# A change to a kernel

A Trainium2 kernel in raw Bass. Each change is traced through the code before it is run; then its result is given, and at the end why.

## The inputs

From the reference program:

~~~python
kernel_name = 'mk_gnn_resnorm_d1_gnn_r8_6ab0a4'
_drawn_inputs = setup_inputs
def setup_inputs(seed: int=0):
    np.random.seed(seed)
    _w = jnp.asarray
    def _rec_inputs():
        import jax
        import jax.numpy as jnp
        _gk = jax.random.key(seed)
        x = -0.0005121 + 1.001 * jax.random.normal(jax.random.fold_in(_gk, 1), (6250, 64), jnp.float32)
        src = jax.random.randint(jax.random.fold_in(_gk, 2), (200000,), 0, 6250, jnp.int32)
        dst = jax.random.randint(jax.random.fold_in(_gk, 3), (200000,), 0, 6250, jnp.int32)
        _o = jnp.argsort(dst, stable=True)
        src = src[_o]
        dst = dst[_o]
        return (x, src, dst)
    x, src, dst = _rec_inputs()
    def _L0_gnn_setup():
        import jax, jax.numpy as jnp
        import numpy as np
        N_NODES = 6250
        N_EDGES = 100000
        IN_CH = 64
        HID = 128
        OUT_CH = 64
        BN_EPS = 1e-05
        key = jax.random.key(seed)
        k = jax.random.split(key, 6)
        x = jax.random.normal(k[0], (N_NODES, IN_CH), dtype=jnp.float32)
        edge_index = jax.random.randint(k[1], (2, N_EDGES), 0, N_NODES, dtype=jnp.int64)
        gamma = jnp.ones((IN_CH,), dtype=jnp.float32)
        beta = jnp.zeros((IN_CH,), dtype=jnp.float32)
        W1 = jax.random.normal(k[2], (2 * IN_CH, HID), dtype=jnp.float32) * 0.05
        b1 = jnp.zeros((HID,), dtype=jnp.float32)
        W2 = jax.random.normal(k[3], (HID, OUT_CH), dtype=jnp.float32) * 0.05
        b2 = jnp.zeros((OUT_CH,), dtype=jnp.float32)
        return {'x': x, 'edge_index': edge_index, 'gamma': gamma, 'beta': beta, 'W1': W1, 'b1': b1, 'W2': W2, 'b2': b2}
    _L0_gnn_all = _L0_gnn_setup()
    _L0_gnn_in = {k: v for k, v in _L0_gnn_all.items() if k in ('gamma', 'beta', 'W1', 'b1', 'W2', 'b2')}
    del _L0_gnn_all
    return {'x': x, 'src': src, 'dst': dst, 'L0_gnn_gamma': _L0_gnn_in['gamma'], 'L0_gnn_beta': _L0_gnn_in['beta'], 'L0_gnn_W1': _L0_gnn_in['W1'], 'L0_gnn_b1': _L0_gnn_in['b1'], 'L0_gnn_W2': _L0_gnn_in['W2'], 'L0_gnn_b2': _L0_gnn_in['b2']}
def setup_inputs(seed=0):
    import zlib
    import numpy as np
    out = dict(_drawn_inputs(seed))
    spreads = {'L0_gnn_gamma': (1.0, 0.2),
     'L0_gnn_beta': (0.0, 0.504),
     'L0_gnn_b1': (0.0, 0.1),
     'L0_gnn_b2': (0.0, 0.1)}
    factors = {}
    for name, (base, spread) in spreads.items():
        noise = np.random.default_rng([zlib.crc32(name.encode()), seed]).standard_normal(out[name].shape)
        drawn = base * np.exp(spread * noise) if base else spread * noise
        out[name] = jnp.asarray(drawn.astype(out[name].dtype))
    for name, factor in factors.items():
        out[name] = (out[name] * factor).astype(out[name].dtype)
    return out
~~~

## The kernel

This version passes the check below. Parts that the changes do not touch are left out, as marked.

~~~python
import concourse.bass as bass
import concourse.mybir as mybir
import numpy as np
from contextlib import ExitStack
def edge_conv_program(nc, x, src, dst, gamma, beta, W1, b1, W2, b2, out):
    f32, i32, bf16 = mybir.dt.float32, mybir.dt.int32, mybir.dt.bfloat16
    ALU, ACT, AX = mybir.AluOpType, mybir.ActivationFunctionType, mybir.AxisListType
    P = 128
    N, C = x.shape
    E = src.shape[0]
    HID = W1.shape[1]
    C1 = C + 1
    TG = 4
    GE = TG * P
    WI = 2
    WE = WI * GE
    SL = 42
    NPC = 3
    SR = SL * NPC
    WB = 7
    NI = -(-E // (2 * WE)) * WI
    NW = -(-(NI // WI) // WB) * WB
    NI = NW * WI
    S = NW * WE
    BASE = (0, E - S)
    TILES = S // P
    SB = 112
    NB = TILES // SB
    PN, TN = P, -(-N // P)
    LR = N - (PN - 1) * TN
    XG = -(-TN // TG)
    TH = -(-TN // 2)
    AG = -(-TH // TG)
    AU = 2 * AG - (TN % 2 if TH % TG == 1 else 0)
    AS = 4
    NOH = 14
    AHEAD = 5
    PICKED = 28
    REST = 8
    NX = 12
    NXB = 8
    NS = 4
    LB = NW - WB
    GROUPS = [(w, w + WB) for w in range(0, LB, WB)] + [(LB, NW - 2), (NW - 2, NW - 1), (NW - 1, NW)]
    ROWS = 64 + SL
    SCALE = -(2.0 ** 112)
    EPS = 1e-5
    FAR = 1.0e6
    GT = -(-E // P)
    ND = 6
    assert C == 64 and HID == P and S <= E < 2 * S and TILES == NB * SB and 0 < LR < TN and PN * TN <= N + SL and TN == 2 * TH - 1 and NW <= P
    assert E - S >= 1 and 2 * S - E >= GE and SB % TG == 0
    total = PICKED * TN
    picked, fill, tiles = [], [], 0
    for k in range(NI):
        if tiles == (len(picked) + 1) * TN:
            picked.append(k + 1)
        want = total * max(k - 1, 0) // (NI - REST) - tiles
        fill.append(max(0, min(want, 9, (len(picked) + 1) * TN - tiles, total - tiles)))
        tiles += fill[k]
    ahead = [min(total, max(sum(fill[0:k + 1]) + AHEAD if k else 0, min(k, 2) * NOH // 2)) for k in range(NI + 1)]
    gathered = [k for k in range(NI) if k not in picked]
    ends = {w1 * WI + 2: (n, w0 % WB, w0 % WB + w1 - w0) for n, (w0, w1) in enumerate(GROUPS)}
    LAST = NI - 3
    first_step = [0] + [k + 1 for k in picked]
    assert len(picked) == PICKED and tiles == total and picked[-1] < LAST and GROUPS[-3][1] * WI + 2 == NI - 2
    assert all(ahead[k] - NOH <= sum(fill[0:k]) for k in range(NI + 1)) and all(fill[k] == 0 for k in range(2))
    def wide_rows(k):
        return k in gathered and gathered.index(k) >= NX
    def wide_slot(i):
        return (i + NX // 2) % NXB
    taken = [k for k in range(NI) if not wide_rows(k)]
    def sides(k):
        return 1 if k == 0 else 2
    def landed(g):
        return 16 * TG * sides(gathered[g])
    def wide_landed(i):
        return 16 * TG * 2 * (i // NXB + 1)
    keys_dram = nc.dram_tensor("keys_dram", [NW, 2 * WE], bf16, kind="Internal").ap()
    reset_dram = nc.dram_tensor("reset_dram", [NW, 2 * WE], bf16, kind="Internal").ap()
    a_dram = nc.dram_tensor("a_dram", [N + SL, NPC, HID], bf16, kind="Internal").ap()
    b_dram = nc.dram_tensor("b_dram", [P * TN, HID], f32, kind="Internal").ap()
    xp_dram = nc.dram_tensor("xp_dram", [N + SL, C], f32, kind="Internal").ap()
    ctx = ExitStack()
    with ctx:
        def sb(name, shape, dt=f32):
            return ctx.enter_context(nc.sbuf_tensor(name, shape, dt))
        def pb(name, shape, dt=f32):
            return ctx.enter_context(nc.psum_tensor(name, shape, dt))
        def sem(name):
            return ctx.enter_context(nc.semaphore(name))
        ident = sb("ident", [P, P])
        ones = sb("ones", [P, P])
        eps_col = sb("eps_col", [P, 1])
        part_col = sb("part_col", [P, 1])
        upper = sb("upper", [P, 1])
        slot0 = sb("slot0", [P, 1])
        slot_row = sb("slot_row", [P, SL])
        slot_rep = sb("slot_rep", [1, SR])
        slot_key = sb("slot_key", [P, 1])
        zeros = sb("zeros", [P, NPC * HID], bf16)
        zeros_f = sb("zeros_f", [P, C])
        src_t = sb("src_t", [P, 2 * NB * P], i32)
        src_ix = sb("src_ix", [P, NB, SB, 2], i32)
        dst_r = sb("dst_r", [NW, 2, WE + 2], i32)
        win_key = sb("win_key", [NW, 2])
        win_pick = sb("win_pick", [NW, 2])
        step_t = sb("step_t", [P, 2, WE + 1])
        order_col = sb("order_col", [NW, 1])
        last_key = sb("last_key", [P, NI, TG, 2])
        first_a = sb("first_a", [1, 2, NW + 1], i32)
        first_o = sb("first_o", [1, 2, NW + 1], i32)
        first_f = sb("first_f", [1, 2, NW + 1])
        span = sb("span", [1, 2, NW])
        order = sb("order", [1, 8])
        in_order = sb("in_order", [1, 1], i32)
        tail_ix = sb("tail_ix", [P, WB], i32)
        tail_f = sb("tail_f", [P, WB])
        tail_far = sb("tail_far", [P, WB])
        xtab = sb("xtab", [P, TN, NPC, C], bf16)
        late = sb("late", [P, 2 * TH * C])
        part = sb("part", [P, C])
        part_sq = sb("part_sq", [P, C])
        w_a = sb("w_a", [P, HID])
        w_b = sb("w_b", [P, HID])
        w_ab = sb("w_ab", [P, HID])
        w_xs = sb("w_xs", [P, HID])
        w2 = sb("w2", [HID, C])
        b1c = sb("b1c", [HID, 1])
        bias1 = sb("bias1", [HID, 1])
        b2b = sb("b2b", [P, C])
        gam = sb("gam", [P, 1])
        bet = sb("bet", [P, 1])
        bn = sb("bn", [P, 6])
        oh = sb("oh", [P, NOH, 2 * GE], bf16)
        node0 = sb("node0", [P, 1])
        minus_key = sb("minus_key", [P, 1])
        xb = sb("xb", [P, NXB, TG, 2, HID])
        kb = sb("kb", [P, NS, 2 * WE], bf16)
        rb = sb("rb", [P, NS, WE], bf16)
        aw = sb("aw", [SR, NS, 2, HID], bf16)
        hid = sb("hid", [HID, 2, 2, GE])
        runmax = sb("runmax", [P, 2, GE])
        xwin = sb("xwin", [ROWS, WB, C])
        bias2 = sb("bias2", [ROWS, WB, C])
        y = sb("y", [ROWS, WB, C])
        norm = sb("norm", [ROWS, 5, WB])
        best = sb("best", [P, 1 + N])
        pair_ix = sb("pair_ix", [P, 2], i32)
        dst_row = sb("dst_row", [1, P], i32)
        col_row = sb("col_row", [1, P], i32)
        msg = sb("msg", [C1, P])
        acc = sb("acc", [P, C1])
        xblk = sb("xblk", [P, C])
        cen_sq = sb("cen_sq", [P, C])
        nrm = sb("nrm", [P, 5])
        yblk = sb("yblk", [P, C])
        src_tv = src_t[:, :].rearrange("p (h b e) -> p h b e", h=2, b=NB)
        src_b = src_t[0:PN, 0:2 * GE]
        xn = late[:, :].rearrange("p (t c) -> p t c", c=C)
        xn_v = late[:, :].rearrange("p (q a) -> p q a", q=TH)
        xf = late[0:C, 0:2 * P]
        node_key = best[0:PN, 0:GE].bitcast(bf16)
        xg = best[:, GE:3 * GE].rearrange("p (u e) -> p u e", u=2)
        onehot = best[0:SR, 3 * GE:5 * GE].bitcast(bf16).rearrange("p (u h e) -> p u h e", u=2, h=2)
        pick = best[:, 5 * GE:5 * GE + 2 * TG * 2 * SL].rearrange("p (u n s) -> p u n s", u=2, s=SL)
        xp = best[:, 7 * GE:9 * GE].rearrange("p (h e) -> p h e", h=2)
        a_st = oh[:, :, :].rearrange("p n e -> p (n e)")[:, 0:2 * AS * TG * NPC * HID]\
            .rearrange("p (s t h w c) -> p s t h w c", s=AS, t=TG, h=2, w=NPC)
        rows = best[:, 10 * GE:10 * GE + 2 * TG * 2 * C1].rearrange("p (u n c) -> p u n c", u=2, c=C1)
        xs = xb[:, :, :, :, :].rearrange("p u t h c -> p (u t h c)").rearrange("p (u t h c) -> p u t h c", t=TG, h=2, c=C)
        a_slots = oh[:, :, :].rearrange("p n e -> p (n e)").bitcast(f32)[:, 0:AS * TG * NPC * HID]\
            .rearrange("p (s e) -> p s e", s=AS)
        b_st = [xb[:, NX // 2 + g, :, :, :] for g in range(2)] + \
            [a_slots[:, g, 0:TG * 2 * HID].rearrange("p (t h c) -> p t h c", t=TG, h=2) for g in (3, 0, 1, 2)] + [xb[:, NX // 2, :, :, :]]
        pair = xs[:, 0, 0, :, :]
        down = best[0:NW, 7 * GE:7 * GE + WE + 1].bitcast(bf16).rearrange("p (h e) -> p h e", h=2)
        a_rows = a_st[:, :, :, :, :, :].rearrange("p s t h w c -> p s (t h) (w c)")
        keys = hid[0:NW, 0, :, :].rearrange("p h e -> p (h e)").bitcast(bf16).rearrange("p (h e) -> p h e", h=2)
        reset = hid[0:NW, 1, :, :].rearrange("p h e -> p (h e)").bitcast(bf16).rearrange("p (h e) -> p h e", h=2)
        step = step_t[0:NW, :, :]
        sums = step_t[:, :, :].rearrange("p h e -> p (h e)")[0:ROWS, 0:WB * C].rearrange("p (w c) -> p w c", c=C)
        res, cen = part[:, :], part_sq[:, :]
        xt = best[:, 0:TH * PN]
        xt_v = xt.rearrange("p (q e) -> p q e", e=PN)
        fold = best[:, TH * PN:TH * PN + P]
        stat = best[:, TH * PN + P:TH * PN + P + 16]
        squares = kb[:, :, :].rearrange("p s e -> p (s e)").bitcast(f32)[:, 0:TH * PN]
        src_f = rb[:, :, :].rearrange("p s e -> p (s e)").bitcast(f32)[0:SB, 0:2 * NB * P]\
            .rearrange("p (h b e) -> p h b e", h=2, b=NB)
        last_r = best[0:NW, 8 * GE:8 * GE + 2 * WE].rearrange("p (h e) -> p h e", h=2)
        ps_x = pb("ps_x", [P, GE])
        ps_h = pb("ps_h", [HID, 2, GE])
        ps_mr = pb("ps_mr", [P, GE])
        ps_acc = pb("ps_acc", [P, GE])
        ps_g = pb("ps_g", [P, 2, GE])
        ps_k = pb("ps_k", [P, GE])
        acc_v = ps_acc[0:ROWS, 0:WB * C1].rearrange("p (w c) -> p w c", c=C1)
        slots_ps = ps_acc[:, GE - SL:GE]
        slots_v = slots_ps.rearrange("p (a n) -> p a n", a=1).to_broadcast([P, TG * 2, SL])
        ps_xt = [ps_x, ps_k]
        ps_a = [ps_x, ps_mr, ps_k, ps_g[:, 1, :]]
        ps_order = ps_acc[0:1, 0:1]
        node_keys_ps = ps_k[0:PN, :].bitcast(bf16)
        ps_sum = ps_g[:, 0, 0:1]
        ps_var = ps_g[:, 0, 1:2]
        ps_bias = ps_g[:, 0, 2:3]
        ps_slot = ps_mr[0:SR, 0:1]
        ps_tail = ps_mr[0:ROWS, 0:WB + 1]
        last_keys_ps = ps_acc[:, 0:TG * NW]
        ps_src = [ps_h[:, 0, :], ps_h[:, 1, :]]
        X_PARTS = [(0, 3 * TG), (3 * TG, TH)]
        SRC_GROUPS = [(1, 3), (3, 5), (5, NB)]
        LAST_GROUPS = [(i, h) for i in range(WI) for h in range(2)]
        consts_ready, ones_ready, zeros_ready = sem("consts_ready"), sem("ones_ready"), sem("zeros_ready")
        cols_ready = sem("cols_ready")
        x_hi, x_rest, x_mid, x_lo = sem("x_hi"), sem("x_rest"), sem("x_mid"), sem("x_lo")
        src_first, src_in, dst_in = sem("src_first"), sem("src_in"), sem("dst_in")
        x_in = [sem(f"x_in{n}") for n in range(2)]
        fold_sum_ready, warm, x_pads_ready, xt_pads_ready = sem("fold_sum_ready"), sem("warm"), sem("x_pads_ready"), sem("xt_pads_ready")
        win_in, par_in = sem("win_in"), sem("par_in")
        pads_ready = sem("pads_ready")
        src_f_ready, src_ps, src_ix_ready = sem("src_f_ready"), sem("src_ps"), sem("src_ix_ready")
        xt_ps, xt_sb = sem("xt_ps"), sem("xt_sb")
        part_ready, sum_ps, mean_ready, sq_ready, var_ps = sem("part_ready"), sem("sum_ps"), sem("mean_ready"), sem("sq_ready"), sem("var_ps")
        std_in, std_ready, fold_ready, bias_ps, weights_ready = sem("std_in"), sem("std_ready"), sem("fold_ready"), sem("bias_ps"), sem("weights_ready")
        keys_ready, reset_ready, step_ready = sem("keys_ready"), sem("reset_ready"), sem("step_ready")
        last_r_ready, last_ps, last_ready = sem("last_r_ready"), sem("last_ps"), sem("last_ready")
        order_ready, order_ps, flag_ready = sem("order_ready"), sem("order_ps"), sem("flag_ready")
        slot_ps, slot_key_ready = sem("slot_ps"), sem("slot_key_ready")
        firsts_ready, tail_ps, tail_ready = sem("firsts_ready"), sem("tail_ps"), sem("tail_ready")
        a_ps, a_hi, a_rest, a_mid, a_lo = sem("a_ps"), sem("a_hi"), sem("a_rest"), sem("a_mid"), sem("a_lo")
        a_out = [sem(f"a_out{s}") for s in range(AS)]
        b_ps, b_even, b_odd, b_first, b_out = sem("b_ps"), sem("b_even"), sem("b_odd"), sem("b_first"), sem("b_out")
        keys_out, xp_out = sem("keys_out"), sem("xp_out")
        dve_step = sem("dve_step")
        rows_in = [sem(f"rows_in{u}") for u in range(NX)]
        wide_in = [sem(f"wide_in{u}") for u in range(NXB)]
        wide_ps = sem("wide_ps")
        key_in = [sem(f"key_in{s}") for s in range(NS)]
        rst_in = [sem(f"rst_in{s}") for s in range(NS)]
        aw_in = [sem(f"aw_in{s}") for s in range(NS)]
        xwin_in = sem("xwin_in")
        src_b_in, node_key_ready, node_ps = sem("src_b_in"), sem("node_key_ready"), sem("node_ps")
        oh_ready, segment_ps = sem("oh_ready"), sem("segment_ps")
        distance, onehot_ready, pick_ready = sem("distance"), sem("onehot_ready"), sem("pick_ready")
        x_ps, x_sb = sem("x_ps"), sem("x_sb")
        hid_ps, hid_sb = sem("hid_ps"), sem("hid_sb")
        msg_ps, turn_ps, run_ready = sem("msg_ps"), sem("turn_ps"), sem("run_ready")
        rows_sb = sem("rows_sb")
        acc_ps, added = sem("acc_ps"), sem("added")
        end_step, end_sq, end_std, xwin_used = sem("end_step"), sem("end_sq"), sem("end_std"), sem("xwin_used")
        y_ready, y_out, tail_out = sem("y_ready"), sem("y_out"), sem("tail_out")
        g_in, g_pair_in, g_x_ps, g_x_sb = sem("g_in"), sem("g_pair_in"), sem("g_x_ps"), sem("g_x_sb")
        g_hid_ps, g_hid_sb, g_msg_ps, g_msg = sem("g_hid_ps"), sem("g_hid_sb"), sem("g_msg_ps"), sem("g_msg")
        g_col, g_merged, g_block, g_acc_ps, g_acc_sb = sem("g_col"), sem("g_merged"), sem("g_block"), sem("g_acc_ps"), sem("g_acc_sb")
        g_step, g_sq, g_std, g_x_in, g_y, g_out = sem("g_step"), sem("g_sq"), sem("g_std"), sem("g_x_in"), sem("g_y"), sem("g_out")
        block = ctx.enter_context(nc.Block())
        def overlapped(ap, start, rows_, width, stride):
            return bass.AP(tensor=ap.tensor, offset=start, ap=[[stride, rows_], [1, width]])
        def unit_tiles(u):
            return min(TG, (TN + 1 - u % 2) // 2 - u // 2 * TG)
        def node_blocks(eng, body):
            with eng.Fori(0, N // P) as b:
                body(b, b * P)
            if N % P:
                body(N // P, N - P)
        def edge_tiles(eng, body):
            with eng.Fori(0, E // P) as i:
                body(i, i * P)
            if E % P:
                body(E // P, E - P)
        @block.sync
        def _(sp):
            for h in range(2):
                tiles = src[BASE[h]:BASE[h] + S].rearrange("(b q e) -> q b e", q=SB, e=P)
                sp.dma_start(src_tv[0:SB, h, 0, :], tiles[:, 0, :]).then_inc(src_first, 16)
            nodes = x[0:(PN - 1) * TN, :].rearrange("(p t) c -> p t c", t=TN)
            rest = x[(PN - 1) * TN:N, :].rearrange("(p t) c -> p t c", p=1)
            for n, (q0, q1) in enumerate(X_PARTS):
                t0, t1 = 2 * q0, min(2 * q1, TN)
                if n == 1:
                    sp.wait_ge(x_pads_ready, 2)
                for p0, p1 in ((0, 112), (112, PN - 1)):
                    sp.dma_start(xn[p0:p1, t0:t1, :], nodes[p0:p1, t0:t1, :]).then_inc(x_in[n], 16)
                sp.dma_start(xn[PN - 1:PN, t0:min(t1, LR), :], rest[:, t0:min(t1, LR), :]).then_inc(x_in[n], 16)
            sp.wait_ge(pads_ready, 2)
            sp.dma_start(dst_r[0:1, 0, 1:WE + 2], overlapped(dst, 0, 1, WE + 1, WE)).then_inc(dst_in, 16)
            sp.dma_start(dst_r[1:97, 0, :], overlapped(dst, WE - 1, 96, WE + 2, WE)).then_inc(dst_in, 16)
            sp.dma_start(dst_r[97:NW, 0, :], overlapped(dst, 97 * WE - 1, NW - 97, WE + 2, WE)).then_inc(dst_in, 16)
            sp.dma_start(dst_r[0:96, 1, :], overlapped(dst, E - S - 1, 96, WE + 2, WE)).then_inc(dst_in, 16)
            sp.dma_start(dst_r[96:NW - 1, 1, :], overlapped(dst, E - S + 96 * WE - 1, NW - 97, WE + 2, WE)).then_inc(dst_in, 16)
            sp.dma_start(dst_r[NW - 1:NW, 1, 0:WE + 1], overlapped(dst, E - WE - 1, 1, WE + 1, WE)).then_inc(dst_in, 16)
            for h in range(2):
                tiles = src[BASE[h]:BASE[h] + S].rearrange("(b q e) -> q b e", q=SB, e=P)
                sp.dma_start(src_tv[0:SB, h, 1:NB, :], tiles[:, 1:NB, :]).then_inc(src_in, 16)
            def load_src(m):
                if m > 0:
                    sp.wait_ge(node_key_ready, m)
                for h in range(2):
                    e0 = BASE[h] + picked[m] * GE
                    sp.dma_start(src_b[:, h * GE:(h + 1) * GE],
                                 src[e0:e0 + GE].rearrange("(a e) -> a e", a=1).to_broadcast([PN, GE])).then_inc(src_b_in, 16)
            sp.wait_ge(keys_ready, 2)
            sp.dma_start(keys_dram, keys[:, :, :].rearrange("w h e -> w (h e)")).then_inc(keys_out, 16)
            sp.wait_ge(reset_ready, 1)
            sp.dma_start(reset_dram, reset[:, :, :].rearrange("w h e -> w (h e)")).then_inc(keys_out, 16)
            sp.wait_ge(zeros_ready, 2)
            sp.dma_start(a_dram[PN * TN:N + SL, :, :].rearrange("n w c -> n (w c)"), zeros[0:N + SL - PN * TN, :]).then_inc(keys_out, 16)
            sp.dma_start(xp_dram[N:N + SL, :], zeros_f[0:SL, :]).then_inc(xp_out, 16)
            sp.wait_ge(src_f_ready, 2)
            load_src(0)
            def load_keys(w):
                s = w % NS
                sp.dma_start(kb[0:SR, s, :], keys_dram[w:w + 1, :].to_broadcast([SR, 2 * WE])).then_inc(key_in[s], 16)
            def load_resets(w):
                s = w % NS
                pair = bass.AP(tensor=reset_dram.tensor, offset=w * 2 * WE, ap=[[WE, 2], [0, C], [1, WE]])
                sp.dma_start(rb[:, s, :], pair).then_inc(rst_in[s], 16)
            table = a_dram[0:PN * TN, :, :].rearrange("(p t) w c -> p t (w c)", t=TN)
            for g in range(AG):
                t0, t1 = 2 * g * TG, min(TN, 2 * g * TG + 2 * TG)
                sp.wait_ge(a_lo, min(2 * g + 2, AU))
                for p0, p1 in ((0, 112), (112, PN)):
                    sp.dma_start(table[p0:p1, t0:t1, :], a_rows[p0:p1, g % AS, 0:t1 - t0, :])\
                        .then_inc(a_out[g % AS], 16)
                if g == 4:
                    sp.wait_ge(keys_out, 48)
                    sp.wait_ge(sq_ready, 1)
                    load_keys(0)
                    sp.wait_ge(src_ix_ready, 5)
                    load_resets(0)
            b_table = b_dram.rearrange("(p t) c -> p t c", t=TN)
            for g in range(AG):
                t0, t1 = 2 * g * TG, min(TN, 2 * g * TG + 2 * TG)
                sp.wait_ge(b_even, g + 1)
                sp.wait_ge(b_odd, min(g + 1, AU - AG))
                for p0, p1 in ((0, 112), (112, PN)):
                    sp.dma_start(b_table[p0:p1, t0:t1, :], b_st[g][p0:p1, :, :, :].rearrange("p t h c -> p (t h) c")[:, 0:t1 - t0, :])\
                        .then_inc(b_first if g == 0 else b_out, 16)
            sp.wait_ge(flag_ready, 1)
            windowed = sp.value_load(in_order[0:1, 0:1], min_val=0, max_val=1)
            def starts(ap, last):
                _, firsts = nc.values_load_multi_w_load_instructions(
                    ap, engines=[mybir.EngineType.SP], min_val=0, max_val=last,
                    skip_runtime_bounds_check_because="in_order is set only where every start lies in 0..last")
                return firsts
            def load_table(w):
                s = w % NS
                firsts = starts(first_a[0:1, :, w], N)
                for h in range(2):
                    sp.dma_start(aw[:, s, h, :], a_dram[bass.ds(firsts[h], SL), :, :].rearrange("n w c -> (n w) c")).then_inc(aw_in[s], 16)
            def load_window(w):
                load_keys(w)
                load_table(w)
                load_resets(w)
            def load_nodes(b):
                if b > 0:
                    sp.wait_ge(xwin_used, b)
                for h in range(2):
                    firsts = starts(first_o[0:1, h, b * WB:(b + 1) * WB], N)
                    for p in range(WB):
                        sp.dma_start(xwin[h * 64:h * 64 + SL, p, :], xp_dram[bass.ds(firsts[p], SL), :]).then_inc(xwin_in, 16)
            def store_nodes(b):
                sp.wait_ge(y_ready, b + 1)
                for w in range(b * WB, (b + 1) * WB):
                    if w > 0:
                        sp.wait_ge(y_out, 32 * w)
                    firsts = starts(first_o[0:1, :, w], N - SL)
                    for h in range(2):
                        sp.dma_start(out[bass.ds(firsts[h], SL), :], y[h * 64:h * 64 + SL, w % WB, :]).then_inc(y_out, 16)
            with sp.If(windowed == 1):
                sp.wait_ge(weights_ready, 2)
                for s in range(AS):
                    sp.wait_ge(a_out[s], 32 * len(range(s, AG, AS)))
                load_table(0)
                for w in range(1, NS):
                    load_window(w)
                load_src(1)
                xw = 96 * (N // 96)
                sp.dma_start(xp_dram[0:xw, :].rearrange("(p t) c -> p (t c)", p=96),
                             x[0:xw, :].rearrange("(p t) c -> p (t c)", p=96)).then_inc(xp_out, 16)
                sp.dma_start(xp_dram[xw:N, :], x[xw:N, :]).then_inc(xp_out, 16)
                sp.wait_ge(xp_out, 48)
                load_nodes(0)
                segment = 2
                for w in range(NW):
                    sp.wait_ge(run_ready, (w + 1) * WI)
                    if w + NS < NW:
                        load_window(w + NS)
                    if segment < PICKED and (w + 1) * WI > first_step[segment - 1] - 5:
                        load_src(segment)
                        segment += 1
                    if w >= WB and w % WB == 1:
                        load_nodes(w // WB)
                    if w >= WB and w % WB == 2:
                        store_nodes(w // WB - 1)
                sp.wait_ge(y_out, 32 * LB)
                sp.wait_ge(tail_out, 16 * WB)
            with sp.Else():
                sp.wait_ge(xp_out, 16)
                sp.wait_ge(b_first, 32)
                sp.wait_ge(b_out, 32 * (AG - 1))
                sp.wait_ge(key_in[0], 16)
                sp.wait_ge(rst_in[0], 16)
                for s in range(AS):
                    sp.wait_ge(a_out[s], 32 * len(range(s, AG, AS)))
                def node_block(b, first):
                    sp.wait_ge(g_step, b * 6 + 2)
                    sp.dma_start(xblk[:, :], x[bass.ds(first, P), :]).then_inc(g_x_in, 16)
                    sp.wait_ge(g_y, b + 1)
                    sp.dma_start(out[bass.ds(first, P), :], yblk[:, :]).then_inc(g_out, 16)
                node_blocks(sp, node_block)
                sp.wait_ge(g_out, 16 + 16 * -(-N // P))
        @block.gpsimd
        def _(pool):
            pool.memset(ident[:, :], 0.0).then_inc(consts_ready, 1)
            pool.wait_ge(consts_ready, 1)
            pool.affine_select(out=ident[:, :], in_=ident[:, :], compare_op=ALU.not_equal, fill=1.0, base=0,
                               pattern=[[-1, P]], channel_multiplier=1).then_inc(consts_ready, 1)
            pool.iota(slot_row[:, :], pattern=[[1, SL]], base=1, channel_multiplier=0,
                      allow_small_or_imprecise_dtypes=True).then_inc(consts_ready, 1)
            pool.iota(slot_rep[:, :], pattern=[[1, SL], [0, NPC]], base=1, channel_multiplier=0,
                      allow_small_or_imprecise_dtypes=True).then_inc(consts_ready, 1)
            pool.iota(part_col[:, :], pattern=[[0, 1]], base=0, channel_multiplier=1,
                      allow_small_or_imprecise_dtypes=True).then_inc(consts_ready, 1)
            def gather(g):
                k = gathered[g]
                b, q = divmod(k * TG, SB)
                for t in range(TG):
                    for h in range(sides(k)):
                        pool.indirect_dma_start(xs[:, g, t, h, :], None, x[:, :],
                                                bass.IndirectOffsetOnAxis(ap=src_ix[:, b, q + t, h:h + 1], axis=0))\
                            .then_inc(rows_in[g], 16)
            def gather_wide(i):
                k = gathered[NX + i]
                u = wide_slot(i)
                if i == 0:
                    pool.wait_ge(b_first, 32)
                    pool.wait_ge(b_out, 32 * (AG - 1))
                if i >= NXB:
                    pool.wait_ge(wide_ps, i - NXB + 1)
                elif i >= NXB - NX // 2:
                    pool.wait_ge(x_ps, 2 * u + 2)
                b, q = divmod(k * TG, SB)
                for t in range(TG):
                    for h in range(2):
                        pool.indirect_dma_start(xb[:, u, t, h, :], None, b_dram[:, :],
                                                bass.IndirectOffsetOnAxis(ap=src_ix[:, b, q + t, h:h + 1], axis=0))\
                            .then_inc(wide_in[u], 16)
            pool.wait_ge(src_ix_ready, 2)
            for g in range(NX):
                gather(g)
            pool.wait_ge(flag_ready, 1)
            windowed = pool.value_load(in_order[0:1, 0:1], min_val=0, max_val=1)
            with pool.If(windowed == 1):
                pool.wait_ge(src_ix_ready, 5)
                for i in range(len(gathered) - NX):
                    gather_wide(i)
                def scatter(p):
                    pool.indirect_dma_start(out[:, :], bass.IndirectOffsetOnAxis(ap=tail_ix[0:ROWS, p:p + 1], axis=0),
                                            y[:, p, :], None, bounds_check=N - 1, oob_is_err=False).then_inc(tail_out, 16)
                pool.wait_ge(tail_ready, 1)
                pool.wait_ge(y_ready, LB // WB + 1)
                pool.wait_ge(y_out, 32 * LB)
                for p in range(WB - 2):
                    scatter(p)
                for p in range(WB - 2, WB):
                    pool.wait_ge(y_ready, len(GROUPS) - WB + p + 1)
                    scatter(p)
            with pool.Else():
                for u in range(NX):
                    pool.wait_ge(rows_in[u], landed(u))
                def edge_tile(i, first):
                    loaded = pool.to_reg(i * 48 + 48)
                    pool.wait_ge(src_ix_ready, 2)
                    pool.wait_ge(g_in, loaded)
                    for side in range(2):
                        pool.indirect_dma_start(pair[:, side, :], None, x[:, :],
                                                bass.IndirectOffsetOnAxis(ap=pair_ix[:, side:side + 1], axis=0)).then_inc(g_pair_in, 16)
                edge_tiles(pool, edge_tile)
        @block.scalar
        def _(act):
            act.wait_ge(pads_ready, 3)
            act.dma_start(first_a[:, 0, :], bass.AP(tensor=dst.tensor, offset=0, ap=[[0, 1], [WE, NW + 1], [1, 1]]),
                          allow_slow_non_contiguous=True).then_inc(win_in, 16)
            act.dma_start(first_a[:, 1, 0:NW], bass.AP(tensor=dst.tensor, offset=E - S, ap=[[0, 1], [WE, NW], [1, 1]]),
                          allow_slow_non_contiguous=True).then_inc(win_in, 16)
            for h in range(2):
                act.dma_start(w_b[h * C:(h + 1) * C, :], W1[C:2 * C, :]).then_inc(par_in, 16)
                act.dma_start(gam[h * C:(h + 1) * C, :], gamma.rearrange("(c a) -> c a", a=1)).then_inc(par_in, 16)
                act.dma_start(bet[h * C:(h + 1) * C, :], beta.rearrange("(c a) -> c a", a=1)).then_inc(par_in, 16)
                act.dma_start(w_a[h * C:(h + 1) * C, :], W1[0:C, :]).then_inc(par_in, 16)
            act.dma_start(w2[:, :], W2).then_inc(par_in, 16)
            act.dma_start(b1c[:, :], b1.rearrange("(c a) -> c a", a=1)).then_inc(par_in, 16)
            act.dma_start(b2b[:, :], b2.rearrange("(a c) -> a c", a=1).to_broadcast([P, C])).then_inc(par_in, 16)
            act.sem_inc(g_out, 16)
            act.sem_inc(g_acc_sb, 1)
            act.sem_inc(g_step, 6)
            act.wait_ge(ones_ready, 2)
            act.activation(bn[:, 2:3], eps_col[:, :], ACT.Sqrt).then_inc(warm, 1)
            for g in range(AG):
                q0, q1 = g * TG, min(TH, g * TG + TG)
                act.wait_ge(xt_ps, g + 1)
                act.activation(xt[:, q0 * PN:q1 * PN], ps_xt[g % 2][:, 0:(q1 - q0) * PN], ACT.Copy, accum_out=stat[:, g:g + 1])\
                    .then_inc(xt_sb, 1)
            act.wait_ge(mean_ready, 1)
            act.wait_ge(xt_pads_ready, 4)
            act.activation(squares, xt, ACT.Square, bias=stat[:, AG + 1:AG + 2], accum_out=stat[:, AG + 2:AG + 3]).then_inc(sq_ready, 1)
            def x_hi_piece(g):
                t0, t1 = g * TG, min(TN, g * TG + TG)
                act.activation(xtab[0:PN, t0:t1, 0, :], xn[0:PN, t0:t1, :], ACT.Copy).then_inc(x_hi, 1)
            for g in range(4):
                x_hi_piece(g)
            act.wait_ge(warm, 1)
            act.wait_ge(std_in, 1)
            act.activation(bn[:, 2:3], bn[:, 1:2], ACT.Sqrt).then_inc(std_ready, 1)
            def split_hi(u):
                n = unit_tiles(u)
                act.wait_ge(a_ps, u // 2 + 1)
                if u >= 2 * AS and u % 2 == 0:
                    act.wait_ge(a_out[u // 2 % AS], 32 * (u // (2 * AS)))
                act.activation(a_st[0:PN, u // 2 % AS, 0:n, u % 2, 0, :],
                               ps_a[u % 4][0:PN, 0:n * HID].rearrange("p (t c) -> p t c", c=HID), ACT.Copy).then_inc(a_hi, 1)
            def split_mid(u):
                n = unit_tiles(u)
                act.wait_ge(a_rest, u + 1)
                act.activation(a_st[0:PN, u // 2 % AS, 0:n, u % 2, 1, :],
                               ps_a[u % 4][0:PN, 0:n * HID].rearrange("p (t c) -> p t c", c=HID), ACT.Copy).then_inc(a_mid, 1)
            act.wait_ge(step_ready, 1)
            act.activation(down[:, :, :], step[:, :, :], ACT.Relu, scale=-1.0, accum_out=order_col[:, :]).then_inc(order_ready, 1)
            split_hi(0)
            for u in range(AU):
                if u + 1 < AU:
                    split_hi(u + 1)
                split_mid(u)
            for g in range(AG):
                n = min(TG, TH - g * TG)
                act.wait_ge(b_ps, g + 1)
                if g >= 2:
                    act.wait_ge(a_out[(AG + g - 2) % AS], 32 * len(range((AG + g - 2) % AS, AG, AS)))
                if g == AG - 1:
                    act.wait_ge(b_first, 32)
                act.activation(b_st[g][0:PN, 0:n, 0, :], ps_a[2 * (AG + g) % 4][0:PN, 0:n * HID].rearrange("p (t c) -> p t c", c=HID),
                               ACT.Copy).then_inc(b_even, 1)
            last_v = last_key[:, :, :, :].rearrange("p (w i) t h -> p t w i h", i=WI)
            def last_piece(n, i, h):
                act.wait_ge(last_ps, n + 1)
                act.activation(last_v[:, :, :, i, h], last_keys_ps.rearrange("p (t w) -> p t w", w=NW), ACT.Copy).then_inc(last_ready, 1)
            def node_keys(m):
                act.wait_ge(src_b_in, 32 * m + 32)
                if m > 0:
                    act.wait_ge(node_ps, m)
                act.activation(node_key, src_b, ACT.Identity, bias=node0[0:PN, :]).then_inc(node_key_ready, 1)
            def window_onehot(k):
                w, i = divmod(k, WI)
                s = w % NS
                if i == 0:
                    act.wait_ge(key_in[s], 16 * (w // NS + 1))
                act.activation(onehot[:, k % 2, :, :],
                               kb[0:SR, s, :].rearrange("p (h e) -> p h e", h=2)[:, :, i * GE:(i + 1) * GE],
                               ACT.Abs, bias=minus_key[0:SR, :]).then_inc(distance, 1)
                act.wait_ge(distance, k + 1)
                act.activation(onehot[:, k % 2, :, :], onehot[:, k % 2, :, :], ACT.Relu, bias=ones[0:SR, 0:1],
                               scale=-1.0).then_inc(onehot_ready, 1)
            act.wait_ge(cols_ready, 2)
            act.wait_ge(keys_out, 48)
            act.wait_ge(b_ps, AG)
            window_onehot(0)
            node_keys(0)
            for g in range(4, XG):
                x_hi_piece(g)
            act.wait_ge(weights_ready, 2)
            act.wait_ge(flag_ready, 1)
            windowed = act.value_load(in_order[0:1, 0:1], min_val=0, max_val=1)
            with act.If(windowed == 1):
                def x_mid_piece(g):
                    t0, t1 = g * TG, min(TN, g * TG + TG)
                    act.wait_ge(x_rest, g + 1)
                    act.activation(xtab[0:PN, t0:t1, 1, :], xn[0:PN, t0:t1, :], ACT.Copy).then_inc(x_mid, 1)
                def norm_square(n, c0, c1):
                    act.wait_ge(end_step, n * ND + 4)
                    if n > 0:
                        act.wait_ge(y_out, 32 * WB * min(n, LB // WB))
                    act.activation(y[:, c0:c1, :], bias2[:, c0:c1, :], ACT.Square).then_inc(end_sq, 1)
                def norm_std(n, c0, c1):
                    act.wait_ge(end_step, n * ND + 5)
                    act.activation(norm[:, 3, c0:c1], norm[:, 2, c0:c1], ACT.Sqrt, bias=eps_col[0:ROWS, :], scale=1.0 / C).then_inc(end_std, 1)
                def take_x(k):
                    act.wait_ge(x_ps, gathered.index(k) + 1)
                    act.activation(xg[:, k % 2, :], ps_x[:, :], ACT.Copy).then_inc(x_sb, 1)
                def take_picked(k):
                    act.wait_ge(segment_ps, picked.index(k) + 1)
                    act.activation(xp, ps_g[:, :, :], ACT.Copy).then_inc(x_sb, 1)
                def take_rows(j):
                    act.wait_ge(turn_ps, j + 1)
                    act.activation(rows[:, j % 2, :, 0:C], ps_mr[:, :].rearrange("p (t c) -> p t c", c=C),
                                   ACT.Copy).then_inc(rows_sb, 1)
                def hidden(k):
                    act.wait_ge(hid_ps, k + 1)
                    act.activation(hid[:, k % 2, :, :], ps_h[:, :, :], ACT.Relu, bias=bias1[:, :]).then_inc(hid_sb, 1)
# ... lines 602 to 639 left out
                def edge_tile(i, first):
                    act.wait_ge(g_merged, i * P + 1)
                    act.dma_start(pair_ix[:, 0:1], src[bass.ds(first, P)].rearrange("(p a) -> p a", a=1)).then_inc(g_in, 16)
                    act.dma_start(pair_ix[:, 1:2], dst[bass.ds(first, P)].rearrange("(p a) -> p a", a=1)).then_inc(g_in, 16)
                    act.dma_start(dst_row[:, :], dst[bass.ds(first, P)].rearrange("(a e) -> a e", a=1)).then_inc(g_in, 16)
                    act.wait_ge(g_x_ps, i + 1)
                    act.activation(xf, ps_x[0:C, 0:2 * P], ACT.Copy).then_inc(g_x_sb, 1)
                    act.wait_ge(g_hid_ps, i + 1)
                    act.activation(hid[:, 0, 0, 0:P], ps_h[:, 0, 0:P], ACT.Relu, bias=bias1[:, :]).then_inc(g_hid_sb, 1)
                edge_tiles(act, edge_tile)
                def node_block(b, first):
                    act.wait_ge(g_acc_ps, b + 1)
                    act.wait_ge(g_step, b * 6 + 1)
                    act.activation(acc[:, :], ps_acc[:, 0:C1], ACT.Copy).then_inc(g_acc_sb, 1)
                    act.wait_ge(g_step, b * 6 + 11)
                    act.activation(cen_sq[:, :], cen[:, :], ACT.Square, accum_out=nrm[:, 2:3]).then_inc(g_sq, 1)
                    act.wait_ge(g_sq, b + 1)
                    act.activation(nrm[:, 3:4], nrm[:, 2:3], ACT.Sqrt, bias=eps_col[:, :], scale=1.0 / C).then_inc(g_std, 1)
                node_blocks(act, node_block)
        @block.vector
        def _(dve):
            done = [0]
            def chain(ins):
                done[0] += 1
                ins.then_inc(dve_step, 1)
                dve.wait_ge(dve_step, done[0])
# ... lines 666 to 723 left out
            def split_rest(u):
                n = unit_tiles(u)
                bank = ps_a[u % 4][0:PN, 0:n * HID].rearrange("p (t c) -> p t c", c=HID)
                dve.wait_ge(a_hi, u + 1)
                dve.tensor_tensor(bank, bank, a_st[0:PN, u // 2 % AS, 0:n, u % 2, 0, :], ALU.subtract).then_inc(a_rest, 1)
            def split_lo(u):
                n = unit_tiles(u)
                bank = ps_a[u % 4][0:PN, 0:n * HID].rearrange("p (t c) -> p t c", c=HID)
                dve.wait_ge(a_mid, u + 1)
                dve.tensor_tensor(a_st[0:PN, u // 2 % AS, 0:n, u % 2, 2, :], bank, a_st[0:PN, u // 2 % AS, 0:n, u % 2, 1, :],
                                  ALU.subtract).then_inc(a_lo, 1)
            def take_src(n):
                b0, b1 = SRC_GROUPS[n]
                dve.wait_ge(src_ps, n + 2)
                dve.tensor_copy(src_ix[:, b0:b1, :, :],
                                ps_src[(n + 1) % 2][:, 0:(b1 - b0) * 2 * SB].rearrange("p (b h q) -> p b q h", h=2, q=SB))\
                    .then_inc(src_ix_ready, 1)
# ... lines 741 to 795 left out
            with dve.If(windowed == 1):
                def take_nodes(m):
                    dve.wait_ge(node_key_ready, m + 1)
                    if m > 0:
                        dve.wait_ge(oh_ready, m * TN)
                    dve.tensor_copy(ps_k[0:PN, :], node_key.bitcast(f32)).then_inc(node_ps, 1)
                    dve.wait_ge(node_ps, m + 1)
                def x_rest_piece(g):
                    t0, t1 = g * TG, min(TN, g * TG + TG)
                    dve.wait_ge(x_hi, g + 1)
                    dve.tensor_tensor(xn[0:PN, t0:t1, :], xn[0:PN, t0:t1, :], xtab[0:PN, t0:t1, 0, :], ALU.subtract).then_inc(x_rest, 1)
                def x_lo_piece(g):
                    t0, t1 = g * TG, min(TN, g * TG + TG)
                    dve.wait_ge(x_mid, g + 1)
                    dve.tensor_tensor(xtab[0:PN, t0:t1, 2, :], xn[0:PN, t0:t1, :], xtab[0:PN, t0:t1, 1, :], ALU.subtract).then_inc(x_lo, 1)
                def node_onehot(n):
                    if n % TN == 0:
                        take_nodes(n // TN)
                    dve.tensor_scalar(oh[0:PN, n % NOH, :], node_keys_ps, n % TN + 0.5, None, ALU.is_equal).then_inc(oh_ready, 1)
                def add_bias(n, c0, c1):
                    wn = c1 - c0
                    dve.tensor_tensor(bias2[:, c0:c1, :], acc_v[:, c0:c1, C:C1].to_broadcast([ROWS, wn, C]),
                                      b2b[0:ROWS, :].rearrange("p (a c) -> p a c", a=1).to_broadcast([ROWS, wn, C]),
                                      ALU.mult).then_inc(added, 1)
                    dve.wait_ge(added, n * 2 + 1)
                    dve.tensor_tensor(sums[:, c0:c1, :], acc_v[:, c0:c1, 0:C], bias2[:, c0:c1, :], ALU.add).then_inc(added, 1)
# ... lines 822 to 836 left out
                def norm_var(n, c0, c1):
                    dve.wait_ge(end_sq, n + 1)
                    dve.tensor_reduce(norm[:, 2, c0:c1], y[:, c0:c1, :], AX.X, ALU.add).then_inc(end_step, 1)
                def norm_scale(n, c0, c1):
                    wn = c1 - c0
                    dve.wait_ge(end_std, n + 1)
                    dve.reciprocal(norm[:, 4, c0:c1], norm[:, 3, c0:c1]).then_inc(end_step, 1)
                    dve.wait_ge(end_step, n * ND + 6)
                    dve.tensor_tensor(y[:, c0:c1, :], bias2[:, c0:c1, :],
                                      norm[:, 4, c0:c1].rearrange("p (w a) -> p w a", a=1).to_broadcast([ROWS, wn, C]),
                                      ALU.mult).then_inc(y_ready, 1)
                n = 0
                for k in range(NI + 3):
                    upto = ahead[min(k, NI)]
                    early = max(n, upto - 4)
                    if k == NI + 2:
                        dve.wait_ge(acc_ps, 1)
                    elif k >= 2:
                        dve.wait_ge(turn_ps, k - 1)
                    if k in ends:
# ... lines 857 to 939 left out
        def _(pe):
# ... lines 941 to 962 left out
            def transpose_src(n):
                b0, b1 = SRC_GROUPS[n]
                for b in range(b0, b1):
                    for h in range(2):
                        c0 = ((b - b0) * 2 + h) * SB
                        last = pe.transpose(ps_src[(n + 1) % 2][:, c0:c0 + SB], src_f[:, h, b, :], ident[0:SB, 0:SB])
                last.then_inc(src_ps, 1)
            def table_tiles(g):
                q0, q1 = g * TG, min(TH, g * TG + TG)
                if g >= 2:
                    pe.wait_ge(a_lo, 2 * g - 2)
                for q in range(q0, q1):
                    for h in range(min(2, TN - 2 * q)):
                        last = pe.matmul(ps_a[(2 * g + h) % 4][0:PN, (q - q0) * HID:(q - q0 + 1) * HID],
                                         xt[h * C:(h + 1) * C, q * PN:(q + 1) * PN], w_ab[h * C:(h + 1) * C, :], start=True, stop=True)
                last.then_inc(a_ps, 1)
# ... lines 979 to 1021 left out
            with pe.If(windowed == 1):
                def wide(n):
                    t = n % TN
                    for h in range(2):
                        last = pe.matmul(ps_g[:, h, :], xtab[0:PN, t, 0:2, :].rearrange("p w c -> p (w c)"),
                                         oh[0:PN, n % NOH, h * GE:(h + 1) * GE], start=t == 0, stop=t == TN - 1)
                    if t == TN - 1:
                        last.then_inc(segment_ps, 1)
                def narrow(n):
                    for h in range(2):
                        pe.matmul(ps_g[h * C:(h + 1) * C, h, :], xtab[0:PN, n % TN, 2, :],
                                  oh[0:PN, n % NOH, h * GE:(h + 1) * GE], start=False, stop=False)
                def select(n, upto):
                    if n < upto and n % TN == 0:
                        parts = (wide, narrow)
                    else:
                        parts = (narrow, wide)
                    for m in range(n, upto):
                        if m < TN and (m % TG == 0 or m == n):
                            pe.wait_ge(x_lo, m // TG + 1)
                        pe.wait_ge(oh_ready, m + 1)
                        parts[0](m)
                    for m in range(n, upto):
                        parts[1](m)
                def last_piece(m, i, h):
                    pe.wait_ge(last_r_ready, h + 1)
                    if m >= 1:
                        pe.wait_ge(last_ready, m)
                    for t in range(TG):
                        e0 = (i * TG + t) * P
                        last = pe.transpose(last_keys_ps[:, t * NW:(t + 1) * NW], last_r[:, h, e0:e0 + P], ident[0:NW, 0:NW])
                    last.then_inc(last_ps, 1)
                def rows_across(k):
                    g = gathered.index(k)
                    pe.wait_ge(rows_in[g], landed(g))
                    for t in range(TG):
                        last = pe.transpose(ps_x[:, t * P:(t + 1) * P], xs[:, g, t, :, :].rearrange("p h c -> p (h c)"), ident[:, :])
                    last.then_inc(x_ps, 1)
                pe.wait_ge(zeros_ready, 4)
                rows_across(0)
                def messages(j):
                    for h in range(2):
                        last = pe.matmul(ps_mr[h * C:(h + 1) * C, :], w2[:, :], hid[:, j % 2, h, :], start=True, stop=True)
                    last.then_inc(msg_ps, 1)
                def turn(j):
                    pe.wait_ge(run_ready, j + 1)
                    for t in range(TG):
                        last = pe.transpose(ps_mr[:, t * P:(t + 1) * P], runmax[:, j % 2, t * P:(t + 1) * P], ident[:, :])
                    last.then_inc(turn_ps, 1)
                def rows_wide(k):
                    i = gathered.index(k) - NX
                    u = wide_slot(i)
                    pe.wait_ge(wide_in[u], wide_landed(i))
                    for h in range(2):
                        for t in range(TG):
                            last = pe.matmul(ps_h[:, h, t * P:(t + 1) * P], xb[:, u, t, h, :], ident[:, :], is_transpose=True,
                                             start=t == 0, stop=False)
                    last.then_inc(wide_ps, 1)
                def hidden_dst(k):
                    w, i = divmod(k, WI)
                    s = w % NS
                    if i == 0:
                        pe.wait_ge(aw_in[s], 32 * (w // NS + 1))
                    for h in range(2):
                        last = pe.matmul(ps_h[:, h, :], aw[:, s, h, :], onehot[:, k % 2, h, :], start=not wide_rows(k), stop=wide_rows(k))
                    if wide_rows(k):
                        last.then_inc(hid_ps, 1)
                def hidden_src(k):
                    for h in range(2):
                        if k in picked:
                            last = pe.matmul(ps_h[:, h, :], w_xs[:, :], xp[:, h, :], start=False, stop=True)
                        else:
                            last = pe.matmul(ps_h[:, h, :], w_xs[h * C:(h + 1) * C, :], xg[h * C:(h + 1) * C, k % 2, :],
                                             start=False, stop=True)
                    last.then_inc(hid_ps, 1)
                def sums_of(j):
                    w, i = divmod(j, WI)
                    p = w % WB
                    pe.wait_ge(pick_ready, j + 1)
                    for t in range(TG):
                        for h in range(2):
                            last = pe.matmul(ps_acc[h * 64:h * 64 + SL, p * C1:(p + 1) * C1], pick[:, j % 2, t * 2 + h, :],
                                             rows[:, j % 2, t * 2 + h, :], start=(i == 0 and t == 0),
                                             stop=(i == WI - 1 and t == TG - 1))
                    if j == NI - 1:
                        last.then_inc(acc_ps, 1)
                def hidden_layer(k):
                    if wide_rows(k):
                        rows_wide(k)
                        hidden_dst(k)
                    else:
                        hidden_dst(k)
                        hidden_src(k)
                def older(k):
                    if k >= 2:
                        pe.wait_ge(rows_sb, k - 1)
                    messages(k - 1)
                    if k >= 2:
                        sums_of(k - 2)
# ... lines 1121 to 1174 left out
                def node_block(b, first):
                    pe.wait_ge(g_acc_sb, b + 1)
                    pe.wait_ge(g_block, b + 1)
                    pe.transpose(ps_acc[:, 0:C1], msg[:, :], ident[0:C1, 0:C1]).then_inc(g_acc_ps, 1)
                node_blocks(pe, node_block)
_INS = ["x", "src", "dst", "L0_gnn_gamma", "L0_gnn_beta", "L0_gnn_W1", "L0_gnn_b1", "L0_gnn_W2", "L0_gnn_b2"]
def kernel(**inputs):
# ... lines 1182 to 1185 left out
    for name in _INS:
        a = np.ascontiguousarray(inputs[name])
        arrays[f"in_{name}"] = a
        args.append(nc.dram_tensor(f"in_{name}", a.shape, mybir.dt.from_np(a.dtype), kind="ExternalInput").ap())
    out = nc.dram_tensor("out_0", inputs["x"].shape, mybir.dt.float32, kind="ExternalOutput").ap()
# ... lines 1191 to 1194 left out
~~~

## The check

Each version is built for the chip and then run in the instruction-level simulator with its race detector on. The run must end, and the outputs must be finite and agree with the reference within bounds. A version can fail by a data race, a semaphore race, a deadlock, NaN or inf, wrong values, a read of memory that it has not written, or a refusal by the build. The simulator fills memory that was never written with NaN and refuses most reads of bytes that still belong to an earlier tile.

## Change 1, to the kernel above

~~~diff
--- before.py
+++ after.py
@@ -429,6 +429,11 @@
                 b, q = divmod(k * TG, SB)
                 for t in range(TG):
                     for h in range(sides(k)):
+                        n = t * sides(k) + h
+                        if n >= 2:
+                            pool.wait_ge(rows_in[g], 16 * (n - 1))
+                        elif g > 0:
+                            pool.wait_ge(rows_in[g - 1], landed(g - 1) - 16 * (1 - n))
                         pool.indirect_dma_start(xs[:, g, t, h, :], None, x[:, :],
                                                 bass.IndirectOffsetOnAxis(ap=src_ix[:, b, q + t, h:h + 1], axis=0))\
                             .then_inc(rows_in[g], 16)
@@ -445,6 +450,11 @@
                 b, q = divmod(k * TG, SB)
                 for t in range(TG):
                     for h in range(2):
+                        n = t * 2 + h
+                        if n >= 2:
+                            pool.wait_ge(wide_in[u], wide_landed(i) - landed(1) + 16 * (n - 1))
+                        elif i > 0:
+                            pool.wait_ge(wide_in[wide_slot(i - 1)], wide_landed(i - 1) - 16 * (1 - n))
                         pool.indirect_dma_start(xb[:, u, t, h, :], None, b_dram[:, :],
                                                 bass.IndirectOffsetOnAxis(ap=src_ix[:, b, q + t, h:h + 1], axis=0))\
                             .then_inc(wide_in[u], 16)
~~~

### Trace

1. Hunk 1, in `gather(g)`: a Pool wait before each gather into `xs[:, g, t, h, :]`. For n >= 2 it is on `rows_in[g]` at 16(n-1). For n of 0 or 1 with g > 0 it is on `rows_in[g - 1]`. Hunk 2, in `gather_wide(i)`: the same on `wide_in[u]`, or on `wide_in[wide_slot(i - 1)]`, before each gather into `xb`. No buffer, bank, shape or increment changes.

2. Values in hunk 1. For g=0, k=0, `sides(0)` is 1, so n runs 0..3. n=0 and n=1 issue freely, n=2 waits for 16, n=3 waits for 32. The gathers issued before these waits can give 32 and 48. For g=1, `sides` is 2 and n runs 0..7. n=0 waits for `rows_in[0]` at 64-16=48, n=1 for 64, n=2 for `rows_in[1]` at 16, n=7 at 96. Before n=7, seven gathers give 112. For g=11, n=0 waits for `rows_in[10]` at 112, n=1 at 128. Every target is reachable.

3. Values in hunk 2. `landed(1)` is 16*4*2 = 128, since only k=0 has one side. For i=0, `wide_landed(0)` = 128, so n=2 waits for 0+16 and n=7 for 96. For i=8, u = (8+6)%8 = 6, the same slot as i=0. `wide_landed(8)` = 256, so n=2 waits for 128+16 = 144. Its n=0 waits on slot 5 (i=7) at 128-16 = 112, its n=1 at 128. For i=9 the previous slot is 6 at 240, then 256. The base equals the earlier rounds' full count, so the arithmetic holds through the last i.

4. Could the waits deadlock? Each target counts only gathers issued earlier on the same Pool queue. Those gathers need `src_ix` (`pool.wait_ge(src_ix_ready, 2)` or 5) and, for wide ones, the existing waits on `b_out`, `wide_ps` or `x_ps`, all passed before issue. The new waits depend on nothing later, so no cycle arises. Pool's earlier constant work precedes them, and `flag_ready` is incremented by another engine without needing Pool's later gathers in the printed lines.

5. Are the data consumers still guarded? `rows_across` waits for `landed(g)`, and `rows_wide` for `wide_landed(i)`, each the full count at its point. Slot reuse in `xb` is still behind `wide_ps` at i-NXB+1 or `x_ps` at 2u+2. The Else branch still waits for `landed(u)` on all NX semaphores. No access to rows lost an order, so data values are unaffected.

6. Which increments can meet the new waits? Take g=0, n=2: `pool.wait_ge(rows_in[g], 16 * (n - 1))` with target 16. The gathers n=0 and n=1 are both issued with no wait between them, and each does `.then_inc(rows_in[g], 16)` on the same semaphore. The Trainium skill's DMA page says that DMAs through one queue are not completion ordered, and that with two in flight sharing a semaphore a partial count can be filled by the later one's engine completions. So 16 may come from gather 0, from gather 1, or from a mix of both. The wait is meant to say that gather 0 ended, but it does not.

7. Does a later wait close it? At n=3 the target is 32 with three gathers issued (48 possible). Any two of the three, or a mix, meet it. At g=1, n=0 the target is 48 of 64, with the same ambiguity. Only the n=1 waits ask for a full count (64 or 128), with nothing else outstanding on that semaphore. The suspicion stays open: each n >= 2 wait and each n=0 wait is a partial count.

8. Do printed waits in the base have this form? `b_first` is kept apart from `b_out`, `src_first` apart from `src_in`, and `store_nodes` waits for `32 * w` with every prior pair issued and nothing more. `load_src(m)` waits for `node_key_ready`, which follows `src_b_in` at 32m, so those counts are full too. The printed DMA waits therefore use full counts; the new form is a different case.

9. Hunk 2 repeats the fault: i=0, n=2 has two wide gathers outstanding on `wide_in[6]`, with target 16. It is met later than hunk 1's. The left-out lines touch neither Pool body.

10. Weighing: deadlock, data race and wrong values are closed by steps 2 to 5. What remains is the partial DMA count, present on every run from the third gather of `gather(0)`. The forecast is a semaphore race report on `rows_in[0]` at the wait for 16. The residual doubt is whether the detector regards same-queue Pool DMAs as ordered.

Verdict before the run: it fails with a semaphore race (chance of passing: 15 in 100).

### Result

The version failed with a semaphore race.

~~~text
SemaphoreRace: Pool (I-4938) waits for semaphore $166 rows_in0 >= 16, which can be met by Pool (I-4932) (incremented it to 16) and also by Pool (I-4935) (incremented it to 32): on hardware the wait may pass after either.
~~~

## Trying a fix

Step 6 found it: `rows_in0 >= 16` is the wait of gather 2 in `gather(0)`, and I-4932 and I-4935 are gathers 0 and 1, giving 16 and 32. Steps 7 and 9 hold too. A repair needs full counts and at most two gathers outstanding per stream.

~~~diff
--- before.py
+++ after.py
@@ -431,8 +431,8 @@
                     for h in range(sides(k)):
                         n = t * sides(k) + h
-                        if n >= 2:
-                            pool.wait_ge(rows_in[g], 16 * (n - 1))
-                        elif g > 0:
-                            pool.wait_ge(rows_in[g - 1], landed(g - 1) - 16 * (1 - n))
+                        if n > 0 and n % 2 == 0:
+                            pool.wait_ge(rows_in[g], 16 * n)
+                        elif n == 0 and g > 0:
+                            pool.wait_ge(rows_in[g - 1], landed(g - 1))
                         pool.indirect_dma_start(xs[:, g, t, h, :], None, x[:, :],
                                                 bass.IndirectOffsetOnAxis(ap=src_ix[:, b, q + t, h:h + 1], axis=0))\
@@ -452,8 +452,8 @@
                     for h in range(2):
                         n = t * 2 + h
-                        if n >= 2:
-                            pool.wait_ge(wide_in[u], wide_landed(i) - landed(1) + 16 * (n - 1))
-                        elif i > 0:
-                            pool.wait_ge(wide_in[wide_slot(i - 1)], wide_landed(i - 1) - 16 * (1 - n))
+                        if n > 0 and n % 2 == 0:
+                            pool.wait_ge(wide_in[u], wide_landed(i) - landed(1) + 16 * n)
+                        elif n == 0 and i > 0:
+                            pool.wait_ge(wide_in[wide_slot(i - 1)], wide_landed(i - 1))
                         pool.indirect_dma_start(xb[:, u, t, h, :], None, b_dram[:, :],
                                                 bass.IndirectOffsetOnAxis(ap=src_ix[:, b, q + t, h:h + 1], axis=0))\
~~~

Each new wait now stands before an even gather and counts every increment issued so far on its semaphore: 32, 64 and 96 inside a full group, 128 across groups, plus 128 per earlier round in hunk 2. Later increments follow the wait in Pool order, so none can stand in. Pairs still bound the gathers outstanding within each stream. All targets are reachable, and no semaphore is added. The small remaining risk is a fault that the first report hid. Chance of passing: 94 in 100.

The patched version passed the check.

The run confirms that full-count waits on both streams pass; it was not run on a chip. The patch cures the fault for the check. It gives up one overlap: an even gather now waits for its odd predecessor too. Full counts on one semaphore are not the only repair: with one semaphore for the even gathers and one for the odd, each gather could wait for the one two before it (not run). "128 across groups" is false after g=0, where the count is 64. No wait links the last `gather` pair to the first `gather_wide` pair, as before. Hunk 2 was not tested alone.

## Why change 1 failed

The rule comes from the message and the Trainium skill's DMA page: issue order on one queue gives no completion order, so while several transfers are in flight together on one semaphore, a partial count names none of them. Before the change the consumers' full counts, `landed(g)` and `wide_landed(i)`, protected these lines, with slot reuse behind `wide_ps` or `x_ps`. They still do, so by the code a chip should not be harmed (not run): an early pass merely loosens the pacing.

On a chip. Only the checker objects to this; by the code and the pages no harm to the result on a chip follows (not run).

The trace in hindsight. Step 6 decided it, and steps 7 and 9 hold. Recounted targets of the change: 16 and 32 for g=0, 48 and 64 at the start of g=1, 112 and 128 at the start of g=11, slot 6 with 144, then 240 and 256 in the wide part. The doubt in step 10, whether the checker treats same-queue Pool DMAs as ordered, is settled for this wait: it does not order the increments of gathers 0 and 1 on `rows_in[0]`. Step 9's second site has the same form. That `flag_ready` comes from another engine follows from the Pool body, which is printed whole; step 4's remark that it needs none of Pool's later gathers rests on lines left out.

To carry over. When a wait is added to throttle DMAs that share one semaphore, look at each wait for increments that its target does not count. Such an increment is safe if it is ordered after the wait, or after the increments that the wait counts. If it is ordered after neither, several transfers can meet the wait, even on one queue and even if no data depends on it.
